# A change to a kernel

A Trainium2 kernel in Tile. Each change is traced through the code before it is run; then its result is given, and at the end why.

## The kernel

This version passes the check below.

~~~python
from contextlib import ExitStack
import concourse.bass as bass
import concourse.tile as tile
from concourse import mybir
from concourse.masks import make_identity
from concourse._compat import with_exitstack
F32 = mybir.dt.float32
BF16 = mybir.dt.bfloat16
I32 = mybir.dt.int32
U8 = mybir.dt.uint8
AF = mybir.ActivationFunctionType
ALU = mybir.AluOpType
AX = mybir.AxisListType
PSUM = bass.MemoryType.PSUM
P = 128
BIG = 1e30
LIMIT = 64.0
LOW = 1e29
@with_exitstack
def kernel_body(
    ctx: ExitStack,
    tc: tile.TileContext,
    x: bass.AP,
    cond: bass.AP,
    mask: bass.AP,
    w_q: bass.AP,
    w_k: bass.AP,
    w_v: bass.AP,
    w_o: bass.AP,
    rms_scale: bass.AP,
    w_c: bass.AP,
    b_c: bass.AP,
    a_k: bass.AP,
    a_v: bass.AP,
    a_r: bass.AP,
    a_o: bass.AP,
    decay: bass.AP,
    first: bass.AP,
    mix_k: bass.AP,
    mix_v: bass.AP,
    mix_r: bass.AP,
    q_right: bass.AP,
    s_gate: bass.AP,
    w_gate: bass.AP,
    w_up: bass.AP,
    w_down: bass.AP,
    out: bass.AP,
):
    nc = tc.nc
    B, S, E = x.shape
    NB, NC = cond.shape
    H = 16
    D = E // H
    FF = w_gate.shape[0]
    T2 = S // P
    E2 = E // P
    FK = (FF + P - 1) // P
    FH = FF // 2
    QSCALE = float(D) ** -0.5
    const = ctx.enter_context(tc.tile_pool(name="const", bufs=1))
    wts = ctx.enter_context(tc.tile_pool(name="wts", bufs=1))
    qp = ctx.enter_context(tc.tile_pool(name="quant", bufs=2))
    io = ctx.enter_context(tc.tile_pool(name="io", bufs=4))
    ps_s = ctx.enter_context(tc.tile_pool(name="ps_s", bufs=4, space=PSUM))
    ps_g = ctx.enter_context(tc.tile_pool(name="ps_g", bufs=4, space=PSUM))
    wk = ctx.enter_context(tc.tile_pool(name="work", bufs=1))
    fast = ExitStack()
    att_p = fast.enter_context(tc.tile_pool(name="att", bufs=1))
    def bank(pool, tag):
        return pool.tile([P, 512], F32, tag=tag, name=tag)
    taken = {"pss": 0, "ps": 0}
    def ps(pool=ps_g, tag="ps"):
        taken[tag] += 1
        return bank(pool, tag)
    x_sb = {}
    def load_x(b):
        if b < B:
            t = io.tile([P, T2, E], F32, tag="x", name="x_sb", bufs=6)
            nc.sync.dma_start(out=t, in_=x[b].rearrange("(t p) e -> p t e", p=P))
            x_sb[b] = t
    flat = lambda a: a.rearrange("p t e -> p (t e)")
    halves = lambda a: a.rearrange("p (t e) -> p t e", t=2)
    lent = lambda tag, bufs=1: wk.tile([P, 2, 256], F32, tag=tag, name=tag, bufs=bufs)
    load_x(0)
    w_in = {}
    def load_w(name, src, tag, bufs=1):
        t = lent(tag, bufs)
        nc.sync.dma_start(out=t, in_=src.rearrange("(t p) c -> p t c", p=P))
        w_in[name] = t
    mask_u = const.tile([P, T2, S], U8, tag="mask_u", name="mask_u")
    rows = const.tile([40, P], F32, tag="rows", name="rows")
    wc_row = const.tile([P, 4, NC], F32, tag="wc_row", name="wc_row")
    load_w("q", w_q, "ek")
    nc.gpsimd.memset(rows, 0.0)
    ident = const.tile([P, P], F32, tag="ident", name="ident")
    make_identity(nc, ident)
    col_of, at = {}, 0
    for name, src, n in (
        ("rms", rms_scale, 2),
        ("bc", b_c, 4),
        ("decay", decay, 2),
        ("first", first, 2),
        ("mix_k", mix_k, 2),
        ("mix_v", mix_v, 2),
        ("mix_r", mix_r, 2),
    ):
        nc.scalar.dma_start(out=rows[at : at + n, :], in_=src.rearrange("(n p) -> n p", p=P))
        col_of[name] = at
        at += n
    for name, src, n in (("cond", cond, NB), ("qr", q_right, 4), ("sg", s_gate[0, 0], 1)):
        nc.scalar.dma_start(out=rows[at : at + n, 0:64], in_=src)
        nc.scalar.dma_start(out=rows[at : at + n, 64:128], in_=src)
        col_of[name] = at
        at += n
    n_rows = at
    load_w("k", w_k, "er")
    nc.sync.dma_start(out=mask_u, in_=mask.rearrange("(t p) k -> p t k", p=P))
    load_w("v", w_v, "kv")
    load_w("o", w_o, "num")
    nc.sync.dma_start(out=wc_row, in_=w_c.rearrange("(t p) c -> p t c", p=P))
    load_w("ak", a_k, "den")
    load_w("av", a_v, "x1T")
    load_w("ar", a_r, "xq")
    load_w("ao", a_o, "yT", 2)
    wT = {}
    cols = const.tile([P, n_rows], F32, tag="cols", name="cols")
    def col(name, i=0, n=1):
        return cols[:, col_of[name] + i : col_of[name] + i + n]
    keep = const.tile([P, T2], F32, tag="keep", name="keep")
    odd = const.tile([P, 1], F32, tag="odd", name="odd")
    par = const.tile([P, 2], F32, tag="par", name="par")
    parq = const.tile([P, 2], F32, tag="parq", name="parq")
    same = const.tile([P, 8, D], F32, tag="same", name="same")
    par8 = const.tile([P, 4, 2], F32, tag="par8", name="par8")
    iv = ident.rearrange("p (a i d) -> p a i d", i=2, d=D)
    nc.vector.tensor_reduce(par8, iv, AX.X, ALU.add)
    nc.vector.tensor_reduce(par, par8.rearrange("p a i -> p i a"), AX.X, ALU.add)
    nc.vector.tensor_scalar(parq, par, QSCALE, None, ALU.mult)
    shift = const.tile([P, E2, NB], F32, tag="shift", name="shift")
    gain = const.tile([P, E2, NB], F32, tag="gain", name="gain")
    mhalf = const.tile([P, T2], F32, tag="mhalf", name="mhalf")
    nc.gpsimd.memset(mhalf, -0.5)
    uu = const.tile([P, E2], F32, tag="uu", name="uu")
    ew_row = const.tile([P, E2, S], F32, tag="ew_row", name="ew_row")
    rotP = wts.tile([P, E2, P], F32, tag="rotP", name="rotP")
    reach = const.tile([P, E2, B], F32, tag="reach", name="reach")
    v_one, xx_lo, a_sum, b_sum = [], [], [], []
    for i in range(2):
        t = att_p.tile([P, T2, H, 2 * D], F32, tag=f"vo{i}", name="v_one")
        nc.gpsimd.memset(t, 0.0)
        v_one.append(t)
    for i in range(2):
        t = const.tile([P, S], F32, tag=f"xx{i}", name="xx_lo")
        nc.gpsimd.memset(t, 0.0)
        xx_lo.append(t)
        for lst, nm in ((a_sum, "as"), (b_sum, "bs")):
            t = const.tile([P, E2, S], F32, tag=f"{nm}{i}", name=nm)
            nc.gpsimd.memset(t, 0.0)
            lst.append(t)
    def turn_w(*names):
        for name in names:
            t = w_in.pop(name)
            yield 0.0, [("dma", 1.7)]
            pt = ps()
            for ct in range(E2):
                for ot in range(E2):
                    nc.tensor.transpose(
                        pt[:, ct * E + ot * P : ct * E + (ot + 1) * P], t[:, ot, ct * P : (ct + 1) * P], ident
                    )
            wT[name] = wts.tile([P, E2, E], F32, tag="wt_" + name, name="wt_" + name)
            nc.scalar.copy(flat(wT[name]), pt)
            yield 0.6, [("act", 0.6)]
    def turn_mask():
        yield 0.0, [("dma", 1.0)]
        pv = ps()
        nc.tensor.transpose(pv[:, 0:n_rows], rows[0:n_rows, :], ident[0:n_rows, 0:n_rows])
        nc.vector.tensor_copy(cols, pv[:, 0:n_rows])
        mask_f = lent("h", 2)
        nc.vector.tensor_scalar(mask_f, mask_u, -1.0, 1.0, ALU.mult, ALU.add)
        yield 0.2, [("dve", 0.2)]
        pkm = ps()
        for kt in range(T2):
            for qt in range(T2):
                nc.tensor.transpose(
                    pkm[:, kt * S + qt * P : kt * S + (qt + 1) * P], mask_f[:, qt, kt * P : (kt + 1) * P], ident
                )
        by_key = pkm.rearrange("p (t q) -> p t q", t=T2)
        some = const.tile([P, T2], F32, tag="some", name="some")
        nc.vector.tensor_reduce(keep, by_key, AX.X, ALU.min)
        for t in v_one:
            for tt in range(T2):
                nc.vector.tensor_copy(t[:, tt, :, D], keep[:, tt : tt + 1].to_broadcast([P, H]))
        nc.vector.tensor_reduce(some, by_key, AX.X, ALU.max)
        nc.vector.tensor_sub(some, some, keep)
        nc.vector.tensor_reduce(odd, some, AX.X, ALU.max)
        yield 0.6, [("dve", 0.7)], [("dve", 1.8)]
    def modulate():
        pc = ps()
        for t in range(4):
            nc.tensor.transpose(pc[0:NC, t * P : (t + 1) * P], wc_row[:, t, :], ident)
        wcT = lent("x1", 4)[0:NC].rearrange("p t e -> p (t e)")
        nc.vector.tensor_copy(wcT, pc[0:NC, :])
        sil = const.tile([NC, NB], F32, tag="sil", name="sil")
        nc.scalar.activation(sil, col("cond", 0, NB)[0:NC], AF.Exp, scale=-1.0)
        nc.vector.tensor_scalar(sil, sil, 1.0, None, ALU.add)
        nc.vector.reciprocal(sil, sil)
        nc.vector.tensor_mul(sil, sil, col("cond", 0, NB)[0:NC])
        yield 0.6, [("dve", 1.3)]
        pm = ps()
        for t in range(4):
            nc.tensor.matmul(
                pm[:, t * NB : (t + 1) * NB], wcT[:, t * P : (t + 1) * P], sil, start=True, stop=True
            )
        for t in range(E2):
            nc.vector.tensor_scalar(shift[:, t, :], pm[:, t * NB : (t + 1) * NB], col("bc", t), None, ALU.add)
            nc.vector.tensor_scalar(
                gain[:, t, :], pm[:, (2 + t) * NB : (3 + t) * NB], col("bc", 2 + t), 1.0, ALU.add, ALU.add
            )
            nc.vector.tensor_scalar(gain[:, t, :], gain[:, t, :], col("rms", t), None, ALU.mult)
        yield 1.5, [("dve", 1.3)]
    def times():
        ew = const.tile([P, E2], F32, tag="ew", name="ew")
        nc.scalar.activation(ew, col("decay", 0, 2), AF.Exp, scale=1.0 / S)
        nc.scalar.activation(uu, col("first", 0, 2), AF.Exp, scale=1.0 / S)
        nc.vector.tensor_copy(ew_row, ew.unsqueeze(2).to_broadcast([P, E2, S]))
        nc.vector.tensor_copy(same, par8.rearrange("p a i -> p (a i)").unsqueeze(2).to_broadcast([P, 8, D]))
        yield 0.0, [("act", 0.4), ("dve", 1.0)]
    def rotation():
        nrm = const.tile([P, NB], F32, tag="nrm", name="nrm")
        ss = const.tile([P, 2], F32, tag="ss", name="ss")
        nc.vector.tensor_mul(nrm, col("cond", 0, NB), col("cond", 0, NB))
        nc.vector.tensor_reduce(ss[:, 0:1], nrm, AX.X, ALU.add)
        nrm2 = const.tile([P, 4], F32, tag="nrm2", name="nrm2")
        nc.vector.tensor_mul(nrm2, col("qr", 0, 4), col("qr", 0, 4))
        nc.vector.tensor_reduce(ss[:, 1:2], nrm2, AX.X, ALU.add)
        nc.vector.tensor_scalar(ss, ss, 1e-8, None, ALU.add)
        rn = const.tile([P, 2], F32, tag="rn", name="rn")
        nc.gpsimd.tensor_tensor(rn, ss, mhalf, ALU.pow)
        mgain = const.tile([P, 1], F32, tag="mgain", name="mgain")
        nc.vector.tensor_mul(mgain, rn[:, 0:1], rn[:, 1:2])
        nc.vector.tensor_mul(mgain, mgain, col("sg"))
        conj = (1.0, -1.0, -1.0, -1.0)
        R = (
            ((0, 1), (1, -1), (2, -1), (3, -1)),
            ((1, 1), (0, 1), (3, 1), (2, -1)),
            ((2, 1), (3, -1), (0, 1), (1, 1)),
            ((3, 1), (2, 1), (1, -1), (0, 1)),
        )
        L = (
            ((0, 1), (1, -1), (2, -1), (3, -1)),
            ((1, 1), (0, 1), (3, -1), (2, 1)),
            ((2, 1), (3, 1), (0, 1), (1, -1)),
            ((3, 1), (2, -1), (1, 1), (0, 1)),
        )
        r_mat = lent("x1", 4)
        l_matT = lent("x1", 4)
        for c in range(4):
            t, h0 = c // 2, 64 * (c % 2)
            rng = slice(h0, h0 + 64)
            for o in range(4):
                i, sg = R[c][o]
                nc.vector.tensor_scalar(
                    r_mat[rng, t, o * 64 : (o + 1) * 64], ident[rng, rng], col("qr", i)[rng], sg * conj[i],
                    ALU.mult, ALU.mult,
                )
                i, sg = L[o][c]
                nc.vector.tensor_scalar(
                    l_matT[rng, t, o * 64 : (o + 1) * 64], ident[rng, rng], col("cond", i)[rng], float(sg),
                    ALU.mult, ALU.mult,
                )
        yield 0.0, [("dve", 7.5)]
        rotT = lent("x1", 4)
        prt = ps()
        for bt in range(E2):
            for ct in range(E2):
                nc.tensor.matmul(
                    prt[:, bt * E : (bt + 1) * E],
                    r_mat[:, ct, bt * P : (bt + 1) * P],
                    l_matT[:, ct, :],
                    start=(ct == 0),
                    stop=(ct == E2 - 1),
                )
        nc.vector.tensor_scalar(flat(rotT), prt, mgain, None, ALU.mult)
        for h in range(2):
            for c in range(4):
                lo = 64 * (c % 2) + 32 * h
                nc.sync.dma_start(
                    out=rotP[32 * c : 32 * c + 32, h, :].rearrange("p (a j) -> p a j", a=4),
                    in_=rotT[lo : lo + 32, c // 2, :].rearrange("p (a h j) -> p h a j", a=4, h=2)[:, h],
                )
        yield 1.75, [("dve", 0.7), ("dma", 6.0)]
    def by_half(a):
        return a.rearrange("p (a h j) -> p h a j", a=4, h=2)
    def as_half(a):
        return a.rearrange("p (h a j) -> p h a j", a=4, h=2)
    def quant(src, dst, np_, n):
        nb = n // 16
        blk = lambda a: a.rearrange("p (b i) -> p b i", i=16)
        am = qp.tile([P, 44], F32, tag="am", name="am")[0:np_, 0:nb]
        rs = qp.tile([P, 44], F32, tag="rs", name="rs")[0:np_, 0:nb]
        v = qp.tile([P, 704], F32, tag="v", name="v")[0:np_, 0:n]
        m = qp.tile([P, 704], BF16, tag="m", name="m")[0:np_, 0:n]
        bc = lambda a: a.unsqueeze(2).to_broadcast([np_, nb, 16])
        nc.vector.tensor_reduce(am, blk(src), AX.X, ALU.max, apply_absolute_value=True)
        nc.vector.tensor_scalar(am, am, -1.0 / 6.0, -1e-12, ALU.mult, ALU.min)
        nc.vector.reciprocal(rs, am)
        nc.vector.scalar_tensor_tensor(blk(v), blk(src), -(1.0 - 2.0**-22), bc(rs), ALU.mult, ALU.mult)
        nc.scalar.activation(m, v, AF.Abs, scale=2.0**22)
        nc.vector.scalar_tensor_tensor(v, m, 1.5 * 2.0**22, v, ALU.max, ALU.add)
        nc.vector.scalar_tensor_tensor(v, m, 1.5 * 2.0**22, v, ALU.max, ALU.subtract)
        nc.vector.tensor_tensor(blk(dst), blk(v), bc(am), ALU.mult)
    QW = {
        512: [("dve", 1.95), ("act", 0.65), ("dve", 2.1)],
        704: [("dve", 2.4), ("act", 0.8), ("dve", 2.65)],
    }
    guT = wts.tile([P, E2, 2 * FF], F32, tag="guT", name="guT")
    downT = wts.tile([P, FK, E], F32, tag="downT", name="downT")
    def in_weights():
        for j in range(0, 2 * FF, 2 * P):
            nt = min(2, (2 * FF - j) // P)
            n = nt * E
            raw = wk.tile([P, FF], F32, tag="h", name="raw", bufs=2)[:, 0:n]
            for jj in range(nt):
                lo, hi = j + jj * P, j + (jj + 1) * P
                for src, base in ((w_gate, 0), (w_up, FF)):
                    a, b = max(lo, base), min(hi, base + FF)
                    if a < b:
                        nc.sync.dma_start(out=raw[a - lo : b - lo, jj * E : (jj + 1) * E], in_=src[a - base : b - base, :])
            wq = wk.tile([P, FF], F32, tag="hq", name="wq", bufs=4)[:, 0:n]
            quant(raw, wq, P, n)
            yield 0.0, [("dma", 1.7)] + QW[512]
            pt = ps()
            for ct in range(E2):
                for jj in range(nt):
                    for a in range(4):
                        lo = jj * E + a * 64 + ct * 32
                        nc.tensor.matmul(
                            pt[32 * a : 32 * a + 32, (ct * nt + jj) * P : (ct * nt + jj + 1) * P],
                            wq[:, lo : lo + 32],
                            ident,
                            start=True,
                            stop=True,
                        )
            nc.scalar.copy(
                guT[:, :, j : j + nt * P], pt[:, 0 : E2 * nt * P].rearrange("p (t n) -> p t n", t=E2)
            )
            yield 1.5, [], [("act", 0.6)]
    def out_weights():
        for t in range(E2):
            raw = wk.tile([P, FF], F32, tag="h", name="raw", bufs=2)
            nc.sync.dma_start(out=raw, in_=w_down[t * P : (t + 1) * P, :])
            wq = wk.tile([P, FF], F32, tag="hq", name="wq", bufs=4)
            quant(raw, wq, P, FF)
            yield 0.0, [("dma", 2.4)] + QW[704]
            for k0 in range(0, FK, 3):
                pt = ps()
                for k in range(k0, k0 + 3):
                    n = min(P, FF - k * P)
                    nc.tensor.transpose(pt[0:n, (k - k0) * P : (k - k0 + 1) * P], wq[:, k * P : k * P + n], ident)
                full = [k for k in range(k0, k0 + 3) if (k + 1) * P <= FF]
                nc.scalar.copy(
                    downT[:, k0 : k0 + len(full), t * P : (t + 1) * P],
                    pt[:, 0 : len(full) * P].rearrange("p (k t) -> p k t", t=P),
                )
                for k in range(k0 + len(full), k0 + 3):
                    n = FF - k * P
                    nc.scalar.copy(downT[0:n, k, t * P : (t + 1) * P], pt[0:n, (k - k0) * P : (k - k0 + 1) * P])
            yield 0.8, [], [("act", 1.2)]
    def project(pool_tile, w, src, n=S):
        for ot in range(E2):
            for ct in range(E2):
                nc.tensor.matmul(
                    pool_tile[:, ot * n : (ot + 1) * n],
                    w[:, ct, ot * P : (ot + 1) * P],
                    src[ct],
                    start=(ct == 0),
                    stop=(ct == E2 - 1),
                )
    def project_rows(pool_tile, w, srcT):
        for tt in range(T2):
            for ct in range(E2):
                nc.tensor.matmul(
                    pool_tile[:, tt * E : (tt + 1) * E],
                    srcT[:, ct, tt * P : (tt + 1) * P],
                    w[:, ct, :],
                    start=(ct == 0),
                    stop=(ct == E2 - 1),
                )
    def transpose_all(pool_tile, src):
        for et in range(E2):
            for tt in range(T2):
                nc.tensor.transpose(
                    pool_tile[:, et * S + tt * P : et * S + (tt + 1) * P], src[:, tt, et * P : (et + 1) * P], ident
                )
    qks, ons, xns, ys, x1s, xqs, hqs = {}, {}, {}, {}, {}, {}, {}
    def enter(b):
        load_x(b + 1)
        pt = ps()
        transpose_all(pt, x_sb[b])
        xT = wk.tile([P, E2, S], F32, tag="xT", name="xT")
        nc.scalar.copy(flat(xT), pt)
        return xT
    def ask(b):
        xT = enter(b)
        srcs = [xT[:, 0, :], xT[:, 1, :]]
        yield 0.55, [("act", 0.6)]
        far = wk.tile([P, 2, E2], F32, tag="far", name="far", bufs=2)
        pq = ps()
        project(pq, wT["q"], srcs)
        qT = att_p.tile([P, E2, 2, S], F32, tag="qT", name="qT", bufs=2)
        for i in range(2):
            nc.scalar.activation(qT[:, :, i, :], halves(pq), AF.Identity, scale=parq[:, i : i + 1])
        nc.vector.tensor_reduce(far[:, 0, :], halves(pq), AX.X, ALU.max, apply_absolute_value=True)
        yield 1.75, [], [("act", 1.3), ("dve", 0.7)]
        pk = ps()
        project(pk, wT["k"], srcs)
        kT = att_p.tile([P, E2, S], F32, tag="kT", name="kT", bufs=2)
        nc.scalar.copy(flat(kT), pk)
        nc.vector.tensor_reduce(far[:, 1, :], halves(pk), AX.X, ALU.max, apply_absolute_value=True)
        nc.vector.tensor_mul(reach[:, :, b], far[:, 0, :], far[:, 1, :])
        yield 1.75, [], [("act", 0.6), ("dve", 0.9)]
        pv = ps()
        project_rows(pv, wT["v"], xT)
        vo = v_one[b % 2]
        for tt in range(T2):
            nc.scalar.activation(
                vo[:, tt, :, 0:D], pv[:, tt * E : (tt + 1) * E].rearrange("p (h d) -> p h d", d=D),
                AF.Identity, scale=keep[:, tt : tt + 1],
            )
        qks[b] = (qT, kT)
        yield 1.75, [], [("act", 0.9)]
    def attend(b):
        (qT, kT), vo = qks.pop(b), v_one[b % 2]
        yield 0.0, [], [], "q"
        def scores(g, kt, w):
            quad = [ps(ps_s, "pss") for _ in range(4)]
            for r in range(4):
                rows_ = slice(32 * r, 32 * r + 32)
                nc.tensor.matmul(
                    quad[r],
                    kT[rows_, g, kt * P : (kt + 1) * P],
                    qT[rows_, g].rearrange("p i q -> p (i q)"),
                    start=True,
                    stop=True,
                )
            for r in range(4):
                nc.scalar.activation(w[:, kt, r].rearrange("p i q -> p (i q)"), quad[r], AF.Exp)
        on = att_p.tile([P, T2, E], F32, tag="on", name="on", bufs=2)
        def values(g, w):
            pu = ps()
            for i in range(2):
                for kt in range(T2):
                    for r in range(4):
                        nc.tensor.matmul(
                            pu[32 * r : 32 * r + 32, i * S : (i + 1) * S],
                            vo[:, kt, 8 * g + 2 * r + i, :],
                            w[:, kt, r, i, :],
                            start=(kt == 0),
                            stop=(kt == T2 - 1),
                        )
            u = att_p.tile([P, 2, S], F32, tag="u", name="u", bufs=2)
            nc.scalar.copy(flat(u), pu)
            return u
        def divide(g, u):
            pt = ps()
            for qt in range(T2):
                for i in range(2):
                    nc.tensor.transpose(
                        pt[:, (2 * qt + i) * P : (2 * qt + i + 1) * P], u[:, i, qt * P : (qt + 1) * P], ident
                    )
            heads = pt.rearrange("p (t i r c) -> p t i r c", t=T2, i=2, r=4)
            rec = att_p.tile([P, T2, 2, 4], F32, tag="rec", name="rec", bufs=2)
            nc.vector.reciprocal(rec, heads[:, :, :, :, D])
            for qt in range(T2):
                nc.vector.tensor_tensor(
                    on[:, qt, g * P : (g + 1) * P].rearrange("p (r i d) -> p i r d", r=4, i=2),
                    heads[:, qt, :, :, 0:D],
                    rec[:, qt].unsqueeze(3).to_broadcast([P, 2, 4, D]),
                    ALU.mult,
                )
        w = [att_p.tile([P, T2, 4, 2, S], F32, tag="w", name="w", bufs=2) for g in range(E2)]
        exps = [("act", 0.6)] * 4
        scores(0, 0, w[0])
        yield 1.1, [], exps, "q"
        scores(0, 1, w[0])
        yield 1.1, exps
        u0 = values(0, w[0])
        yield 1.95, [], [("act", 0.6)], "q"
        scores(1, 0, w[1])
        yield 1.1, [], exps
        divide(0, u0)
        yield 0.55, [], [("dve", 0.9)], "q"
        scores(1, 1, w[1])
        yield 1.1, exps
        u1 = values(1, w[1])
        yield 1.95, [("act", 0.6)]
        divide(1, u1)
        ons[b] = on
        yield 0.55, [("dve", 0.9)]
    def leave(b, oT=None):
        if oT is None:
            pt = ps()
            transpose_all(pt, ons.pop(b))
            oT = att_p.tile([P, E2, S], F32, tag="oT", name="oT")
            nc.scalar.copy(flat(oT), pt)
            yield 0.55, [("act", 0.6)]
        po = ps()
        project_rows(po, wT["o"], oT)
        rn_ = wk.tile([P, T2, E], F32, tag="rnorm", name="rnorm")
        ms = wk.tile([P, T2], F32, tag="ms", name="ms", bufs=2)
        for tt in range(T2):
            nc.scalar.activation(
                rn_[:, tt, :], po[:, tt * E : (tt + 1) * E], AF.Square, accum_out=ms[:, tt : tt + 1]
            )
        nc.vector.tensor_scalar(ms, ms, 1.0 / E, 1e-6, ALU.mult, ALU.add)
        rstd = wk.tile([P, T2], F32, tag="rstd", name="rstd", bufs=2)
        nc.gpsimd.tensor_tensor(rstd, ms, mhalf, ALU.pow)
        for tt in range(T2):
            nc.scalar.activation(
                rn_[:, tt, :], po[:, tt * E : (tt + 1) * E], AF.Identity, scale=rstd[:, tt : tt + 1]
            )
        yield 1.75, [("act", 1.1), ("dve", 0.2), ("pool", 0.8), ("act", 1.1)]
        pn = ps()
        transpose_all(pn, rn_)
        xm = wk.tile([P, E2, S], F32, tag="xm", name="xm", bufs=2)
        xx = xx_lo[b % 2]
        for r, dst, src in (
            (slice(0, 64), slice(1, S), slice(0, S - 1)), (slice(64, P), slice(0, S - 1), slice(1, S)),
        ):
            nc.scalar.activation(
                xx[r, dst], pn[r, src], AF.Identity, bias=shift[r, 0, b : b + 1], scale=gain[r, 0, b : b + 1]
            )
        for et in range(E2):
            nc.scalar.activation(
                xm[:, et, :], pn[:, et * S : (et + 1) * S], AF.Identity,
                bias=shift[:, et, b : b + 1], scale=gain[:, et, b : b + 1],
            )
        xns[b] = (xm, xx)
        yield 0.55, [("act", 2.2)]
    def mix(b):
        xm, xx = xns.pop(b)
        d = wk.tile([P, S], F32, tag="d", name="d")
        nc.gpsimd.tensor_sub(d, xm[:, 0, :], xx)
        mx = {}
        for nm in ("k", "v", "r"):
            mx[nm] = wk.tile([P, S], F32, tag="mx" + nm, name="mx")
            nc.vector.scalar_tensor_tensor(mx[nm], d, col("mix_" + nm), xx, ALU.mult, ALU.add)
        yield 0.0, [("pool", 0.8), ("dve", 0.5)], [("dve", 1.0)]
        ek = wk.tile([P, E2, S], F32, tag="ek", name="ek")
        er = wk.tile([P, E2, S], F32, tag="er", name="er")
        kv = wk.tile([P, E2, S], F32, tag="kv", name="kv")
        sa, sb = a_sum[b % 2], b_sum[b % 2]
        def scan(dst, src):
            for t in range(E2):
                nc.vector.tensor_tensor_scan(
                    dst[:, t, 1:S], ew_row[:, t, 1:S], src[:, t, 0 : S - 1], 0.0, ALU.mult, ALU.add
                )
        pr = ps()
        project(pr, wT["ak"], [mx["k"], xm[:, 1, :]])
        nc.scalar.activation(flat(ek), pr, AF.Exp)
        scan(sb, ek)
        yield 1.75, [], [("act", 0.6), ("dve", 1.4)]
        pr = ps()
        project(pr, wT["av"], [mx["v"], xm[:, 1, :]])
        nc.vector.tensor_mul(flat(kv), flat(ek), pr)
        scan(sa, kv)
        yield 1.75, [], [("dve", 2.1)]
        pr = ps()
        project(pr, wT["ar"], [mx["r"], xm[:, 1, :]])
        nc.scalar.activation(flat(er), pr, AF.Exp, scale=-1.0)
        num = wk.tile([P, E2, S], F32, tag="num", name="num")
        den = wk.tile([P, E2, S], F32, tag="den", name="den")
        for t in range(E2):
            nc.vector.scalar_tensor_tensor(den[:, t, :], ek[:, t, :], uu[:, t : t + 1], sb[:, t, :], ALU.mult, ALU.add)
        nc.vector.scalar_tensor_tensor(flat(den), flat(er), 1.0, flat(den), ALU.add, ALU.mult)
        nc.vector.reciprocal(flat(den), flat(den))
        for t in range(E2):
            nc.vector.scalar_tensor_tensor(num[:, t, :], kv[:, t, :], uu[:, t : t + 1], sa[:, t, :], ALU.mult, ALU.add)
        yT = wk.tile([P, E2, S], F32, tag="yT", name="yT", bufs=2)
        nc.vector.tensor_mul(flat(yT), flat(num), flat(den))
        ys[b] = yT
        yield 1.75, [("act", 0.6), ("dve", 6.8)]
    def rotate(b):
        px = ps()
        project_rows(px, wT["ao"], ys.pop(b))
        x1 = wk.tile([P, T2, E], F32, tag="x1", name="x1", bufs=4)
        xb = x_sb.pop(b)
        for tt in range(T2):
            nc.vector.tensor_add(
                as_half(x1[:, tt, :]), by_half(px[:, tt * E : (tt + 1) * E]), by_half(xb[:, tt, :])
            )
        x1s[b] = x1
        yield 1.75, [("dve", 0.8)]
        pt = ps()
        transpose_all(pt, x1)
        x1T = wk.tile([P, E2, S], F32, tag="x1T", name="x1T")
        nc.scalar.copy(flat(x1T), pt)
        yield 0.55, [("act", 0.6)]
        prot = ps()
        for tt in range(T2):
            for h in range(2):
                nc.tensor.matmul(
                    prot[:, tt * E + h * P : tt * E + (h + 1) * P],
                    x1T[:, h, tt * P : (tt + 1) * P],
                    rotP[:, h, :],
                    start=True,
                    stop=True,
                )
        xq = wk.tile([P, T2, E], F32, tag="xq", name="xq")
        quant(prot, flat(xq), P, T2 * E)
        yield 1.0, QW[512]
        pt = ps()
        transpose_all(pt, xq)
        xqT = wk.tile([P, E2, S], F32, tag="xqT", name="xqT", bufs=2)
        nc.scalar.copy(flat(xqT), pt)
        xqs[b] = xqT
        yield 0.55, [("act", 0.6)]
    def hidden(b, tt):
        yield 0.0, [], [], 2
        xqT = xqs[b]
        h = wk.tile([P, FF], F32, tag="h", name="h", bufs=2)
        for f in range(2):
            fs = slice(f * FH, (f + 1) * FH)
            pg, pup = ps(), ps()
            for dst, base in ((pg, 0), (pup, FF)):
                for ct in range(E2):
                    nc.tensor.matmul(
                        dst[:, 0:FH],
                        xqT[:, ct, tt * P : (tt + 1) * P],
                        guT[:, ct, base + f * FH : base + (f + 1) * FH],
                        start=(ct == 0),
                        stop=(ct == E2 - 1),
                    )
            th = wk.tile([P, FH], F32, tag="th", name="th", bufs=2)
            nc.scalar.activation(th, pg[:, 0:FH], AF.Tanh, scale=0.5)
            nc.vector.scalar_tensor_tensor(th, th, 1.0, pg[:, 0:FH], ALU.add, ALU.mult)
            nc.vector.scalar_tensor_tensor(h[:, fs], th, 0.5, pup[:, 0:FH], ALU.mult, ALU.mult)
            if f == 0:
                yield 2.4, [], [("act", 0.5), ("dve", 1.1)], 2
        hqs[b, tt] = wk.tile([P, FF], F32, tag="hq", name="hq", bufs=4)
        quant(h, hqs[b, tt], P, FF)
        yield 2.4, [], [("act", 0.5), ("dve", 1.1)] + QW[704]
    def down(b, tt):
        hq, x1 = hqs.pop((b, tt)), x1s[b]
        hT = wk.tile([P, FK, P], F32, tag="hT", name="hT", bufs=2)
        for k0 in range(0, FK, 3):
            pt = ps()
            for k in range(k0, k0 + 3):
                n = min(P, FF - k * P)
                nc.tensor.transpose(
                    pt[0:n, (k - k0) * P : (k - k0 + 1) * P], hq[:, k * P : k * P + n], ident
                )
            full = [k for k in range(k0, k0 + 3) if (k + 1) * P <= FF]
            nc.scalar.copy(
                hT[:, k0 : k0 + len(full), :],
                pt[:, 0 : len(full) * P].rearrange("p (k t) -> p k t", t=P),
            )
            for k in range(k0 + len(full), k0 + 3):
                n = FF - k * P
                nc.scalar.copy(hT[0:n, k, :], pt[0:n, (k - k0) * P : (k - k0 + 1) * P])
        yield 0.85, [("act", 1.1)]
        pdn = ps()
        for k in range(FK):
            n = min(P, FF - k * P)
            nc.tensor.matmul(
                pdn[:, 0:E], hT[0:n, k, :], downT[0:n, k, :], start=(k == 0), stop=(k == FK - 1)
            )
        res = io.tile([P, E], F32, tag="res", name="res")
        nc.vector.tensor_add(by_half(res), by_half(pdn[:, 0:E]), as_half(x1[:, tt, :]))
        nc.sync.dma_start(out=out[b, tt * P : (tt + 1) * P, :], in_=res)
        yield 2.6, [], [("dve", 0.45)]
    def drive(lanes):
        busy = {e: [] for e in ("act", "dve", "pool", "dma")}
        free = {"pss": [0.0] * 4, "ps": [0.0] * 4}
        now, done = 0.0, {}
        at_, ready, need = [0] * len(lanes), [0.0] * len(lanes), [1] * len(lanes)
        def book(eng, t, us):
            at = len(busy[eng])
            for k, (a, b) in enumerate(busy[eng]):
                if t + us <= a:
                    at = k
                    break
                t = max(t, b)
            busy[eng].insert(at, (t, t + us))
            return t + us
        while True:
            open_ = {}
            for i, lane in enumerate(lanes):
                if at_[i] < len(lane) and all(n in done for n in lane[at_[i]][1]):
                    room = free["pss"][3] if need[i] == "q" else free["ps"][need[i] - 1]
                    open_[i] = max([ready[i], now, room] + [done[n] for n in lane[at_[i]][1]])
            if not open_:
                break
            soonest = min(open_.values())
            i = min(j for j in open_ if open_[j] <= soonest + 0.05)
            gen, _, name = lanes[i][at_[i]]
            taken.update(ps=0, pss=0)
            step = next(gen, None)
            if step is None:
                done[name] = ready[i]
                at_[i] += 1
                need[i] = 1
                continue
            pe, chain, side, need[i] = tuple(step) + ([], 1)[len(step) - 2 :]
            if pe:
                now = open_[i] + pe
            ends = []
            for work in (chain, side):
                t = (now if pe else open_[i]) + 0.2
                for eng, us in work:
                    t = book(eng, t, us) + 0.1
                    ends.append(t)
                if work is chain:
                    ready[i] = t
            for tag, n in taken.items():
                for k in range(n):
                    free[tag].append(ends[min(k, len(ends) - 1)] if ends else now)
                del free[tag][0:n]
        assert all(n == len(lane) for n, lane in zip(at_, lanes))
        return now, done, busy
    def after(b, *names):
        return [n for n in names if b >= 0]
    batches = range(B)
    with tc.manual_schedule(engines={mybir.EngineType.PE}):
        took = drive(
            [
                [
                    (turn_w("q", "k", "v"), [], "Wq"), (turn_mask(), [], "Wm"), (turn_w("o"), [], "Wo"),
                    (modulate(), [], "Ws"), (times(), [], "Wt"), (turn_w("ak", "av", "ar", "ao"), [], "Wa"),
                    (rotation(), [], "Wr"),
                ],
                [(in_weights(), [], "Wi"), (out_weights(), [], "Wd")],
                [
                    (hidden(b, tt), ["Wi", f"R{b}"] + after(b - 2, f"D{b - 2}{tt}"), f"H{b}{tt}")
                    for b in batches for tt in range(T2)
                ],
                [(ask(b), ["Wq", "Wm"] + after(b - 2, f"A{b - 2}"), f"Q{b}") for b in batches],
                [(attend(b), [f"Q{b}"] + after(b - 2, f"L{b - 2}"), f"A{b}") for b in batches],
                [(mix(b), ["Wa", "Wt", f"L{b}"] + after(b - 2, f"R{b - 2}"), f"M{b}") for b in batches],
                [
                    (rotate(b), ["Wr", f"M{b}"] + after(b - 2, f"H{b - 2}1") + after(b - 4, f"D{b - 4}1"), f"R{b}")
                    for b in batches
                ],
                [(leave(b), ["Wo", "Ws", f"A{b}"] + after(b - 2, f"M{b - 2}"), f"L{b}") for b in batches],
                [(down(b, tt), ["Wd", f"H{b}{tt}"], f"D{b}{tt}") for b in batches for tt in range(T2)],
            ]
        )
    print("drive:", took[0])
    for b in batches:
        print(b, *[f"{n}{took[1][n]:.0f}" for n in (f"Q{b}", f"A{b}", f"L{b}", f"M{b}", f"R{b}", f"H{b}0", f"H{b}1", f"D{b}0", f"D{b}1")])
    print({n:round(v) for n,v in took[1].items() if n[0]=='W'}, {e:sum(b-a for a,b in v) for e,v in took[2].items()})
    pb = ps()
    nc.tensor.matmul(
        pb[:, 0 : E2 * B], same.rearrange("p h d -> p (h d)"), reach.rearrange("p t b -> p (t b)"),
        start=True, stop=True,
    )
    most = wk.tile([P, 1], F32, tag="most", name="most")
    nc.vector.tensor_reduce(most, pb[:, 0 : E2 * B], AX.X, ALU.max)
    nc.vector.scalar_tensor_tensor(most, odd, 1e9, most, ALU.mult, ALU.add)
    pb = ps()
    nc.tensor.transpose(pb[0:1, 0:P], most, ident)
    top = wk.tile([1, 1], F32, tag="top", name="top")
    nc.vector.tensor_reduce(top, pb[0:1, 0:P], AX.X, ALU.max)
    within = wk.tile([1, 1], I32, tag="within", name="within")
    nc.vector.tensor_scalar(within, top, LIMIT / QSCALE, None, ALU.is_le)
    fast.close()
    def exact(b, mask_b, v_pad, sl):
        xT = enter(b)
        srcs = [xT[:, 0, :], xT[:, 1, :]]
        pq = ps()
        project(pq, wT["q"], srcs)
        qT = sl.tile([P, E2, S], F32, tag="qT", name="qT")
        nc.scalar.mul(flat(qT), pq, QSCALE)
        pk = ps()
        project(pk, wT["k"], srcs)
        kT = []
        for i in range(2):
            t = sl.tile([P, E2, S], F32, tag=f"kT{i}", name="kT")
            nc.vector.tensor_scalar(flat(t), pk, par[:, i : i + 1], None, ALU.mult)
            kT.append(t)
        pv = ps()
        project_rows(pv, wT["v"], xT)
        for i in range(2):
            for tt in range(T2):
                nc.scalar.copy(
                    v_pad[:, tt].rearrange("p (a i) d -> p a i d", i=2)[:, :, i, i * D : (i + 1) * D],
                    pv[:, tt * E : (tt + 1) * E].rearrange("p (a i d) -> p a i d", i=2, d=D)[:, :, i, :],
                )
        sums = sl.tile([P, T2, H], F32, tag="sums", name="sums")
        pu = ps(ps_s, "pss")
        for hp in range(H // 2):
            g, r = hp // 4, slice(32 * (hp % 4), 32 * (hp % 4) + 32)
            pT = sl.tile([P, 2, T2, S], F32, tag="pT", name="pT")
            for qt in range(T2):
                sp = ps()
                for i in range(2):
                    nc.tensor.matmul(
                        sp[:, i * S : (i + 1) * S], qT[r, g, qt * P : (qt + 1) * P], kT[i][r, g, :],
                        start=True, stop=True,
                    )
                neg = sl.tile([P, 2, S], F32, tag="neg", name="neg")
                low = sl.tile([P, 2], F32, tag="low", name="low")
                ex = sl.tile([P, 2, S], F32, tag="ex", name="ex")
                for i in range(2):
                    nc.vector.tensor_tensor_reduce(
                        out=neg[:, i, :],
                        in0=sp[:, i * S : (i + 1) * S],
                        in1=mask_b[:, qt, :],
                        scale=-1.0,
                        scalar=LOW,
                        op0=ALU.add,
                        op1=ALU.min,
                        accum_out=low[:, i : i + 1],
                    )
                    nc.scalar.activation(
                        ex[:, i, :], neg[:, i, :], AF.Exp, bias=low[:, i : i + 1], scale=-1.0,
                        accum_out=sums[:, qt, 2 * hp + i : 2 * hp + i + 1],
                    )
                pt = ps()
                for i in range(2):
                    for kt in range(T2):
                        nc.tensor.transpose(
                            pt[:, (i * T2 + kt) * P : (i * T2 + kt + 1) * P],
                            ex[:, i, kt * P : (kt + 1) * P],
                            ident,
                        )
                nc.scalar.copy(
                    pT[:, :, :, qt * P : (qt + 1) * P], pt.rearrange("p (i k q) -> p i k q", i=2, k=T2)
                )
            for i in range(2):
                for kt in range(T2):
                    nc.tensor.matmul(
                        pu[r, g * S : (g + 1) * S], v_pad[:, kt, 2 * hp + i, :], pT[:, i, kt, :],
                        start=(i == 0 and kt == 0), stop=(i == 1 and kt == T2 - 1),
                    )
        rec = sl.tile([P, T2, H], F32, tag="rec", name="rec")
        nc.vector.reciprocal(rec, sums)
        recx = sl.tile([P, T2, E], F32, tag="recx", name="recx")
        for tt in range(T2):
            nc.gpsimd.tensor_copy(
                recx[:, tt, :].rearrange("p (h d) -> p h d", d=D),
                rec[:, tt, :].unsqueeze(2).to_broadcast([P, H, D]),
            )
        pd = ps()
        transpose_all(pd, recx)
        un = sl.tile([P, E2, S], F32, tag="un", name="un")
        nc.scalar.copy(flat(un), pu)
        oT = sl.tile([P, E2, S], F32, tag="oT", name="oT")
        nc.vector.tensor_mul(flat(oT), flat(un), pd)
        yield from leave(b, oT)
    ok = nc.values_load(within, min_val=0, max_val=1)
    with tc.If(ok < 1):
        with tc.tile_pool(name="slow", bufs=1) as sl:
            mask_u = sl.tile([P, T2, S], U8, tag="mask_u", name="mask_u")
            nc.sync.dma_start(out=mask_u, in_=mask.rearrange("(t p) k -> p t k", p=P))
            mask_b = sl.tile([P, T2, S], F32, tag="mask_b", name="mask_b")
            nc.vector.tensor_scalar(mask_b, mask_u, -BIG, None, ALU.mult)
            v_pad = sl.tile([P, T2, H, 2 * D], F32, tag="v_pad", name="v_pad")
            nc.gpsimd.memset(v_pad, 0.0)
            load_x(0)
            for b in range(B):
                for stage in (
                    exact(b, mask_b, v_pad, sl), mix(b), rotate(b), hidden(b, 0), down(b, 0), hidden(b, 1), down(b, 1)
                ):
                    for _ in stage:
                        pass
_INS = [
    "x", "cond_256", "mask_SxS_bk1", "L0_cond_Wq", "L0_cond_Wk", "L0_cond_Wv", "L0_cond_Wo",
    "L0_cond_rms_scale", "L0_cond_Wc", "L0_cond_bc", "L0_attn_Wk", "L0_attn_Wv", "L0_attn_Wr",
    "L0_attn_Wo", "L0_attn_spatial_decay", "L0_attn_spatial_first", "L0_attn_mix_k",
    "L0_attn_mix_v", "L0_attn_mix_r", "L0_cond2_q_right", "L0_cond2_spectral_gate",
    "L0_ffn_w_gate", "L0_ffn_w_up", "L0_ffn_w_down",
]
def kernel(**inputs):
    import numpy as _np
    import concourse.bacc as _bacc
    import concourse.tile as _tile
    from concourse import mybir as _mybir
    from concourse.bass_utils import run_bass_kernel_spmd as _run
    nc = _bacc.Bacc("TRN2", target_bir_lowering=False, num_devices=1)
    arrays, args = {}, []
    for name in _INS:
        a = _np.ascontiguousarray(inputs[name])
        arrays[f"in_{name}_dram"] = a
        args.append(
            nc.dram_tensor(f"in_{name}_dram", a.shape, _mybir.dt.from_np(a.dtype), kind="ExternalInput").ap()
        )
    shape = inputs["x"].shape
    args.append(nc.dram_tensor("out_0_dram", shape, _mybir.dt.float32, kind="ExternalOutput").ap())
    with _tile.TileContext(nc) as tc:
        kernel_body(tc, *args)
    r = _run(nc, [arrays], core_ids=[0])
    return r.results[0]["out_0_dram"]
~~~

## The check

Each version is built for the chip and then run in the instruction-level simulator with its race detector on. The run must end, and the outputs must be finite and agree with the reference within bounds. A version can fail by a data race, a semaphore race, a deadlock, NaN or inf, wrong values, a read of memory that it has not written, or a refusal by the build. The simulator fills memory that was never written with NaN and refuses most reads of bytes that still belong to an earlier tile. Tile gives a tile its slot at its first write; tiles of one tag take their slots in the order in which the code first writes them, while other ready work may be reordered; a deadlock over slots is found when the kernel is built.

## Change 1, to the kernel above

~~~diff
--- before.py
+++ after.py
@@ -639,7 +639,7 @@
                 yield 2.4, [], [("act", 0.5), ("dve", 1.1)], 2
         hqs[b, tt] = wk.tile([P, FF], F32, tag="hq", name="hq", bufs=4)
         quant(h, hqs[b, tt], P, FF)
-        yield 2.4, [], [("act", 0.5), ("dve", 1.1)] + QW[704]
+        yield 2.4, [("act", 0.5), ("dve", 1.1)] + QW[704]
     def down(b, tt):
         hq, x1 = hqs.pop((b, tt)), x1s[b]
         hT = wk.tile([P, FK, P], F32, tag="hT", name="hT", bufs=2)
@@ -699,7 +699,7 @@
             if step is None:
                 done[name] = ready[i]
                 at_[i] += 1
-                need[i] = 1
+                ready[i], need[i] = 0.0, 1
                 continue
             pe, chain, side, need[i] = tuple(step) + ([], 1)[len(step) - 2 :]
             if pe:
@@ -729,20 +729,20 @@
                     (modulate(), [], "Ws"), (times(), [], "Wt"), (turn_w("ak", "av", "ar", "ao"), [], "Wa"),
                     (rotation(), [], "Wr"),
                 ],
-                [(in_weights(), [], "Wi"), (out_weights(), [], "Wd")],
+                [(attend(b), [f"Q{b}"] + after(b - 2, f"L{b - 2}"), f"A{b}") for b in batches],
+                [(leave(b), ["Wo", "Ws", f"A{b}"] + after(b - 2, f"M{b - 2}"), f"L{b}") for b in batches],
+                [
+                    (rotate(b), ["Wr", f"M{b}"] + after(b - 2, f"H{b - 2}1") + after(b - 4, f"D{b - 4}1"), f"R{b}")
+                    for b in batches
+                ],
+                [(mix(b), ["Wa", "Wt", f"L{b}"] + after(b - 2, f"R{b - 2}"), f"M{b}") for b in batches],
+                [(ask(b), ["Wq", "Wm"] + after(b - 2, f"A{b - 2}"), f"Q{b}") for b in batches],
                 [
                     (hidden(b, tt), ["Wi", f"R{b}"] + after(b - 2, f"D{b - 2}{tt}"), f"H{b}{tt}")
                     for b in batches for tt in range(T2)
                 ],
-                [(ask(b), ["Wq", "Wm"] + after(b - 2, f"A{b - 2}"), f"Q{b}") for b in batches],
-                [(attend(b), [f"Q{b}"] + after(b - 2, f"L{b - 2}"), f"A{b}") for b in batches],
-                [(mix(b), ["Wa", "Wt", f"L{b}"] + after(b - 2, f"R{b - 2}"), f"M{b}") for b in batches],
-                [
-                    (rotate(b), ["Wr", f"M{b}"] + after(b - 2, f"H{b - 2}1") + after(b - 4, f"D{b - 4}1"), f"R{b}")
-                    for b in batches
-                ],
-                [(leave(b), ["Wo", "Ws", f"A{b}"] + after(b - 2, f"M{b - 2}"), f"L{b}") for b in batches],
                 [(down(b, tt), ["Wd", f"H{b}{tt}"], f"D{b}{tt}") for b in batches for tt in range(T2)],
+                [(in_weights(), [], "Wi"), (out_weights(), [], "Wd")],
             ]
         )
     print("drive:", took[0])
~~~

### Trace

1. The hunks, in order.
   - `hidden`, last yield: the work list moves from `side` to `chain`. Only the Python model in `drive` reads it.
   - `drive`: when a generator ends, `ready[i]` becomes 0.0.
   - Lane list: the order becomes weights, attend, leave, rotate, mix, ask, hidden, down, with `in_weights`/`out_weights` last. This alters the emission order of PE instructions and the first-write order of shared tags `h`, `hq`, `ps`. No shape, index or bank size is edited.

2. Is the two-element yield legal? `tuple(step) + ([], 1)[len(step) - 2 :]` with length 2 appends both, so side is `[]` and need is 1. `ends` then gets seven entries. That step takes `pg` and `pup`, and `ends[min(k, ...)]` for k=0,1 exists. It closes there.

3. Does the moved work change lane timing? `ready[i]` is now the end of the quant chain, so the next hidden starts about 1.6 + 5.85 us plus gaps after its second matmul step. One hidden takes about 12 to 13 us in the model instead of about 5.

4. Does `ready = 0.0` let a lane emit before its inputs? `open_` still requires `all(n in done ...)`, and `done[name]` is set only when the generator is exhausted. Every reader named in a dependency list is therefore emitted after its writers, and Tile sees the RAW edges in that order. Only modelled times shift.

5. Are the dependency lists intact after the move? Hidden keeps `Wi`, `R{b}`, `D{b-2}`; ask keeps `Wq`, `Wm`, `A{b-2}`; attend, leave, mix, rotate and down keep theirs. So `guT`, `downT`, `wT`, `rotP`, `keep` and `cols` have writers before readers. `turn_mask` writes `cols` before the same lane's `modulate` reads it.

6. Tags lent to weights: `ek`, `er`, `kv`, `num`, `den`, `yT` are read by `turn_w`, before mix, which needs `Wa`. `x1T` and `xq` wait through `Wr`. `x1` has 4 slots: `wcT`, `r_mat`, `l_matT`, `rotT` precede rotate. Later rotate(b) needs `D{b-4}1`, so x1(4) follows the last read of x1(0). Closed by those lists.

7. Tag `hq` has 4 slots, and PE order is fixed. Hidden does not require `Wd`, while down does. If H00, H01, H10 and H11 all write `hq` before the second `wq` of `out_weights`, that `wq` needs a fifth slot. The slot's release is a down transpose placed later on PE than the `wq` transposes: a deadlock. Does the last-placed lane reach that?

8. Numbers, with FF taken as 704 from `QW` and the quant tiles. `in_weights` makes 6 trips, each about 7 us of chain plus 1.5 us of PE, so Wi falls near 50 to 65 us. R0 follows ask, attend, leave, mix and rotate, also near 55 to 65; R1 is some 20 us or more later. After Wi, `out_weights` opens at `now` with pe 0.

9. Can priority starve it? After each hidden PE step with an empty chain, ready is `now + 0.2`, beyond the 0.05 tie window, so a lane open at `now` gets its turn unless another is ready. The first `wq` goes out almost at once. The second needs about 9 us of chain, 0.8 us of PE and some DVE contention. H11's quant needs R1 and three earlier hiddens at about 12 us each, by step 3 about 40 us after H00 starts. The second `wq` comes first by a wide margin, on estimates.

10. Tag `h`, 2 slots: `raw` is released by its own quant, which waits on no later PE work; a hidden `h` is released by its own quant, behind its lane's second-half matmuls, and that lane finishes one `h` before it starts the next. `hq` afterwards: H(b,tt) follows D(b-2,tt), so at most four are live.

11. Tag `x`, 6 slots: `load_x(b+1)` sits in ask(b). With R2 delayed, trouble begins only when ask(8) precedes R2. Ask(8) needs A6, which is behind more than 100 us of PE work, while R2 needs only H01. B is not printed. Downstream lanes now rank above ask, which holds the run-ahead back.

12. PSUM: each step allocates, writes and evacuates its own banks, and PE order equals emission order, so a reordered lane list leaves no bank held across a yield.

13. Weighing: no data fault is visible. The riskiest place is the second `wq` in `out_weights` against four live `hq` tiles. It is closed by hidden's longer chain and the 0.2 us gap, though by estimate rather than by a dependency. The forecast is a pass, with a build-time slot deadlock as the alternative.

Verdict before the run: it passes the check (chance of passing: 77 in 100).

### Result

The version deadlocked.

~~~text
DeadlockException: Deadlock detected!
Tile x_sb_3264 (needed by I-3265, InstDMACopy from kernel.py::79) is waiting for a slot of tag 'x' of pool 'io' (bufs=6); all of that tag's slots are held by x_sb_1566, x_sb_1917, x_sb_2164, x_sb_2464, x_sb_2728, x_sb_3004.
If the tiles on a line above must be live at the same time, raise bufs= for their tag or give some of them another tag.
  line 890, in kernel: with _tile.TileContext(nc) as tc:
~~~

## Trying a fix

Step 11 found this: seventh live tile `x_sb_3264`, six slots held from `x_sb_1566` on, awaiting a `rotate` placed too late. The lane reorder lets `ask` run ahead; it needs an `R{b - 5}` edge. Step 7's `hq` risk likewise lacks an edge, so later hiddens get `Wd`.

~~~diff
--- before.py
+++ after.py
@@ -737,7 +737,10 @@
                 ],
                 [(mix(b), ["Wa", "Wt", f"L{b}"] + after(b - 2, f"R{b - 2}"), f"M{b}") for b in batches],
-                [(ask(b), ["Wq", "Wm"] + after(b - 2, f"A{b - 2}"), f"Q{b}") for b in batches],
                 [
-                    (hidden(b, tt), ["Wi", f"R{b}"] + after(b - 2, f"D{b - 2}{tt}"), f"H{b}{tt}")
+                    (ask(b), ["Wq", "Wm"] + after(b - 2, f"A{b - 2}") + after(b - 5, f"R{b - 5}"), f"Q{b}")
+                    for b in batches
+                ],
+                [
+                    (hidden(b, tt), ["Wi", f"R{b}"] + after(b - 1, "Wd") + after(b - 2, f"D{b - 2}{tt}"), f"H{b}{tt}")
                     for b in batches for tt in range(T2)
                 ],
~~~

`ask(b)` loads x(b+1) only after `rotate(b-5)` has read the tile six before it, so six slots suffice. Before `Wd` only two hidden `hq` tiles can live, beside two `wq`. Neither edge closes a cycle: `R{b - 5}` needs no later ask, and `Wd` waits for no lane but its own. The remaining risk is a second slot fault under the new order; the other tags' dependency lists appear to cover them. Chance of passing: 90 in 100.

The patched version passed the check.

The run confirms that the patched version builds and passes; it was not run on a chip. The patch cures the slot cycle but adds more order than needed: an `R{b - 6}` edge would break it, so `R{b - 5}` gives up one batch of run-ahead. The `Wd` edge was never tested alone and gives up early hiddens. "Step 11 found this" is too generous: that step judged the run-ahead held back.

## Why change 1 failed

The deciding rule comes from `manual_schedule` and the slot count: with PE order fixed, ask(k+6) must not be placed before rotate(k). The dependency lists stop only at ask(k+8), which reaches R(k). Before the change only `drive`'s choice protected the tag. Near-ties go to the lowest lane index, and `hidden` and `in_weights`, which gate rotate, stood ahead of `ask`; that the change starved them is likely, not printed.

On a chip. The build stops while the instructions are being ordered, so no program exists and nothing reaches a chip.

The trace in hindsight. Step 11 found the right place and closed it wrongly. It noted that "trouble begins only when ask(8) precedes R2", then relied on elapsed PE work and on "Downstream lanes now rank above ask". The printed diff shows otherwise: attend, leave, rotate and mix rank above `ask`, but `hidden`, `down` and `in_weights` rank below it. R2 needs `Wr` and M2 as well as H01, not "only H01"; H01 needs `Wi`, so rotate is gated by lanes that lose ties to ask. Following `after(b - 2, ...)` back from ask(8) gives A6, L4, M2 and R0, with no R2.

Step 6 did close `x1` by a dependency, `D{b-4}1`; the same test on `x` would have failed. Step 13 then named `hq` as the riskiest place, while the message names `x`. Step 2 miscounts without consequence: the moved chain has two entries plus the three of `QW[704]`, so `ends` gets five entries, not seven.

Step 4's "Only modelled times shift" is too narrow: `drive` picks the next lane, and so the PE order, by those times.

Step 3's total is about right: 4.8 us of PE, 7.45 us of work and about 1.1 us of gaps make roughly 13 us, and the model delays `done` for H by that chain. Step 9's estimate for `hq` was not contradicted by the message, and no run tested it. The patched version keeps the new lane order and puts a dependency in place of both estimates, on `x` and on `hq`.

To carry over. When lanes of a manually ordered engine are re-ranked, trace for each rotating tag the dependency chain from the first work on that engine that needs the (bufs+1)-th tile back to the last reader of the first tile. Where the chain reaches neither that reader nor the last reader of any other of the first bufs tiles, and these readers need work on that engine that can be placed later, only scheduling preference protects the tag, so check every lane that gates them.
